# A change to a kernel

A Trainium2 kernel in Tile for eight cores. Each change is traced through the code before it is run; then its result is given, and at the end why.

## The inputs

From the reference program:

~~~python
kernel_name = 'mk_macaron_d2_jaxref_r8_ce9458'
~~~

The reference program's inputs, by name, type and shape, before any split over the cores:

~~~text
L0_attn_x: bfloat16 [2, 1024, 512]
L0_attn_w_qkv: bfloat16 [768, 512]
L0_attn_b_qkv: bfloat16 [768]
L0_attn_w_o: bfloat16 [512, 512]
L0_attn_b_o: bfloat16 [512]
L0_ffn_W: bfloat16 [512, 512]
L0_ffn_lora_A: bfloat16 [32, 512]
L0_ffn_lora_B: bfloat16 [512, 32]
L0_ffn_magnitude: bfloat16 [512]
L1_attn_w_qkv: bfloat16 [768, 512]
L1_attn_b_qkv: bfloat16 [768]
L1_attn_w_o: bfloat16 [512, 256]
L1_attn_b_o: bfloat16 [512]
L1_ffn_W_base: bfloat16 [512, 512]
L1_ffn_b_base: bfloat16 [512]
L1_ffn_W_router: bfloat16 [8, 512]
L1_ffn_lora_A: bfloat16 [8, 16, 512]
L1_ffn_lora_B: bfloat16 [8, 512, 16]
~~~

## The kernel

This version passes the check below. Parts that the changes do not touch are left out, as marked.

~~~python
import numpy as np
import ml_dtypes
import concourse.bass as bass
import concourse.tile as tile
from concourse import mybir
from concourse.libnrt import (
    PhysicalAddress,
    get_dma_mask_from_physical,
    logical_to_physical_core_id,
)
from concourse.kernels.custom_comms.operand import DstId, remote_transfer
BF = mybir.dt.bfloat16
F32 = mybir.dt.float32
U32 = mybir.dt.uint32
AF = mybir.ActivationFunctionType
ALU = mybir.AluOpType
NEG = -30000.0
SAFE = 70.0
def input_shard_spec():
    return {"L0_attn_x": ("core_a", None, None)}
def peers_of(arm):
    slot = arm.node_id_4 & 1
    rank = arm.logical % 8
    first = arm.logical - rank
    return rank, {
        r: logical_to_physical_core_id(first % 128 + r, slot, trn_type="TRN2")
        for r in range(8)
    }
# ... lines 29 to 44 left out
def split_mask(mask, n, limit=16):
    eng = [e for e in range(16) if mask >> e & 1][:limit]
    per = len(eng) // n
    return [sum(1 << e for e in eng[per * i : per * i + per]) for i in range(n)]
def constants():
# ... lines 50 to 76 left out
    parts = [swap, oneh, selk, selo, seld, np.ones((128, 128), np.float32), -np.tile(oneh, (1, 8)), blk, blk32, sel4]
# ... lines 78 to 98 left out
def kernel(tc, ins, outs):
# ... lines 100 to 108 left out
    PE, DVE, ACT, POOL = nc.tensor, nc.vector, nc.scalar, nc.gpsimd
    ET = mybir.EngineType
    sb = tc.tile_pool(name="sb", bufs=1)
    wk = tc.tile_pool(name="wk", bufs=2)
    pp = tc.tile_pool(name="pp", bufs=4)
    with sb as sb, wk as wk, pp as pp:
        def manual():
            return tc.manual_schedule(engines={ET.PE, ET.DVE, ET.Activation, ET.Pool})
        def banks():
            return tc.tile_pool(name="banks", bufs=7, space=bass.MemoryType.PSUM, reuse_waits="tile")
# ... lines 119 to 121 left out
        x0 = [sb.tile([128, 512], BF, name=f"x0_{t}") for t in range(2)]
# ... lines 123 to 127 left out
        def load(name, shape, src, eng=nc.sync, dt=BF):
            t = sb.tile(shape, dt, name=name)
            eng.dma_start(out=t[:], in_=src)
            return t
# ... lines 132 to 135 left out
        W0 = sb.tile([128, 4, 512], BF, name="W0")
# ... lines 137 to 140 left out
        Wq0 = sb.tile([128, 6, 512], BF, name="Wq0")
# ... lines 142 to 151 left out
        def row_bc(name):
            return ins[name].rearrange("(o d) -> o d", o=1).broadcast_to([128, 512])
# ... lines 154 to 159 left out
        B1 = sb.tile([128, 4, 8, 16], BF, name="B1")
# ... lines 161 to 174 left out
        ones = cst[:, 928:1056]
# ... lines 176 to 181 left out
        idle = sb.tile([128, 512], BF, name="idle")
        DVE.memset(idle[:], 0.0)
        def spin(o):
            PE.matmul(o, lhsT=idle[:, 0:128], rhs=idle[:], start=True, stop=True, skip_group_check=True)
        mhalf = sb.tile([128, 8], F32, name="mhalf")
        POOL.memset(mhalf[:], -0.5)
        warm = sb.tile([128, 1], F32, name="warm")
        ACT.activation(warm[:], mhalf[:, 0:1], AF.Exp)
        VO = sb.tile([128, 8, 8, 32], BF, name="VO")
        xall = sb.tile([128, 16, 512], BF, name="xall")
        def rstd_of(v, n=1):
            r = wk.tile([128, n], F32, name="rstd", tag="rstd", bufs=4)
            POOL.tensor_tensor(r[:], v, mhalf[:, 0:n], op=ALU.pow)
            return r
        def cp(eng, o, i, scale=None):
            if eng is ACT:
                ACT.activation(o, i, AF.Copy, scale=1.0 if scale is None else scale)
            elif scale is None:
                eng.tensor_copy(o, i)
            else:
                eng.tensor_scalar(o, i, scale, None, op0=ALU.mult)
        class X:
            def __init__(self, t, s):
                self.t, self.s = t, s
        def new_x(i):
            return X(
                [sb.tile([128, 512], F32, name=f"x{i}_{t}", tag=f"x_{t}", bufs=2) for t in range(2)],
                [sb.tile([128, 1], F32, name=f"xs{i}_{t}") for t in range(2)],
            )
        def centred(x, t):
            ns = wk.tile([128, 1], F32, name="ns", tag="ns")
            DVE.tensor_scalar(ns[:], x.s[t][:], -1.0, None, op0=ALU.mult)
            xc = wk.tile([128, 512], BF, name="xc", tag="xc")
            DVE.tensor_scalar(xc[:], x.t[t][:], 512.0, x.s[t][:], op0=ALU.mult, op1=ALU.subtract)
            q = wk.tile([128, 1], F32, name="q", tag="q")
            junk = wk.tile([128, 512], BF, name="junk", tag="junk")
            ACT.activation(junk[:], x.t[t][:], AF.Square, bias=ns[:], scale=512.0, accum_out=q[:])
            v = wk.tile([128, 1], F32, name="v", tag="v")
            POOL.tensor_scalar(v[:], q[:], 1.0 / 512.0, 1e-5 * 512.0 * 512.0, op0=ALU.mult, op1=ALU.add)
            return xc, rstd_of(v[:])
        def flipped(bank, xc, t):
            tp = bank("tp", BF)
            for k in range(4):
                PE.transpose(tp[:, 128 * k : 128 * k + 128], xc[:, 128 * k : 128 * k + 128], ident)
            xT = wk.tile([128, 4, 128], BF, name="xT", tag="xT")
            cp(DVE, xT[:], tp[:, 0:512].rearrange("p (k f) -> p k f", k=4))
            return xT
# ... lines 229 to 241 left out
        def norm_stats(x, t):
            ns = wk.tile([128, 1], F32, name="ns", tag="ns")
            DVE.tensor_scalar(ns[:], x.s[t][:], -1.0 / 512.0, None, op0=ALU.mult)
            q = wk.tile([128, 1], F32, name="q", tag="q")
            junk = wk.tile([128, 512], BF, name="junk", tag="junk")
            ACT.activation(junk[:], x.t[t][:], AF.Square, bias=ns[:], accum_out=q[:])
            v = wk.tile([128, 1], F32, name="v", tag="v")
            POOL.tensor_scalar(v[:], q[:], 1.0 / 512.0, 1e-5, op0=ALU.mult, op1=ALU.add)
            return ns, rstd_of(v[:])
        def normed_T(bank, keep, x, stats):
            hT = wk.tile([128, 4, 256], BF, name="hT", tag="hT", bufs=1)
            for t in range(2):
                h = wk.tile([128, 512], BF, name="h", tag="xc")
                DVE.tensor_scalar(h[:], x.t[t][:], stats[t][0][:], stats[t][1][:], op0=ALU.add, op1=ALU.mult)
                tp = bank("tp", BF)
                for k in range(4):
                    PE.transpose(tp[:, 128 * k : 128 * k + 128], h[:, 128 * k : 128 * k + 128], ident)
                keep(1)
                cp(ACT, hT[:, :, 128 * t : 128 * t + 128], tp[:, 0:512].rearrange("p (k f) -> p k f", k=4))
            return hT
        def proj(o, lhs, hT):
            for k in range(4):
                PE.matmul(o, lhsT=lhs(k), rhs=hT[:, k, :], start=k == 0, stop=k == 3)
        def slot(kb):
            return 2 * (kb % 4) + kb // 4
        def exchange(dst, src, pieces, stream):
            with tc.collective(replica_groups=[list(range(8))], shared_outs=[dst], sems=1, stream=stream) as cc:
                n_inc = 0
                for arm in tc.SwitchCoreId([ET.Pool], n=256):
# ... lines 271 to 289 left out
                    cc.remote_dma_fused(tr)
                cc.wait_inc(cc.sems[0], n_inc, acquire=[dst])
        with banks() as ps, manual():
            def bank(name, dt=F32):
                return ps.tile([128, 512 if dt == F32 else 1024], dt, name=name, tag="b")
            spun = ps.tile([128, 512], F32, name="spun", bufs=1)
            def keep(n):
                for _ in range(n):
                    spin(spun[:])
            keep(4)
            xin = X(x0, [sb.tile([128, 1], F32, name=f"xs0_{t}") for t in range(2)])
# ... lines 301 to 303 left out
            BT = sb.tile([32, 512], BF, name="BT")
            DVE.tensor_copy(BT[:], tp[0:32, 0:512])
            DVE.reduce_sum(xin.s[0][:], x0[0][:], axis=mybir.AxisListType.X)
            junk = wk.tile([128, 512], BF, name="junk", tag="junk")
            ACT.activation(junk[:], x0[1][:], AF.Copy, accum_out=xin.s[1][:])
            eff = sb.tile([128, 4, 512], BF, name="eff")
            ssq = sb.tile([128, 4], F32, name="ssq")
            xcs0 = []
            def eff_block(b):
                o = bank("eff")
                PE.matmul(o[:], lhsT=BT[:, 128 * b : 128 * b + 128], rhs=A0[:], start=True, stop=True)
                DVE.tensor_tensor(eff[:, b], o[:], W0[:, b], op=ALU.add)
                junk = wk.tile([128, 512], BF, name="junk", tag="junk")
                ACT.activation(junk[:], eff[:, b], AF.Square, accum_out=ssq[:, b : b + 1])
# ... lines 318 to 322 left out
            for t in range(2):
                xc0.append(wk.tile([128, 512], BF, name="xc", tag="xc"))
# ... lines 325 to 329 left out
            magT = sb.tile([128, 4], F32, name="magT")
            DVE.tensor_copy(magT[:], tpm[:, 0:4])
            r0 = []
            for t in range(2):
                q = wk.tile([128, 1], F32, name="q", tag="q")
                junk = wk.tile([128, 512], BF, name="junk", tag="junk")
                ACT.activation(junk[:], xc0[t][:], AF.Square, accum_out=q[:])
                v = wk.tile([128, 1], F32, name="v", tag="v")
# ... lines 338 to 340 left out
            WkT = sb.tile([128, 4, 3, 128], BF, name="WkT")
# ... lines 342 to 351 left out
            dg = [sb.tile([128, 128], BF, name=f"dg{b}") for b in range(4)]
            sW = sb.tile([128, 4], F32, name="sW")
# ... lines 354 to 356 left out
            WfT = sb.tile([128, 4, 512], BF, name="WfT")
# ... lines 358 to 380 left out
            WqT = sb.tile([128, 2, 4, 512], BF, name="WqT")
            def q_blocks(dst, src_of):
                v = dst.rearrange("p (h r s d) -> p h r s d", h=4, r=4, s=2)
                for blk in range(2):
                    for sw in range(2):
                        o = v[:, :, 2 * blk : 2 * blk + 2, sw, :]
                        PE.transpose(o.rearrange("p h r d -> p r h d"), src_of(blk), swap if sw else ident)
            def q_weights(gg, k2, tp, eng):
                for k in range(2):
                    q_blocks(
                        tp[:, 512 * k : 512 * k + 512],
                        lambda blk: Wq0[:, 2 * gg + blk, 256 * k2 + 128 * k : 256 * k2 + 128 * k + 128],
                    )
                cp(
                    eng,
                    WqT[:, gg, 2 * k2 : 2 * k2 + 2, :],
                    tp[:, 0:1024].rearrange("p (k f) -> p k f", k=2),
                )
# ... lines 399 to 402 left out
            bq0c = sb.tile([128, 6], BF, name="bq0c")
            DVE.tensor_copy(bq0c[:], tp[:, 0:6])
            kcol = sb.tile([128, 2], F32, name="kcol")
# ... lines 406 to 414 left out
            qrow = sb.tile([1, 1024], BF, name="qrow")
            ACT.copy(qrow[:], qtp[0:1, :])
            kn = sb.tile([128, 258], BF, name="kn")
            kt = [wk.tile([128, 256], F32, name=f"kt{a}", bufs=1) for a in range(2)]
            ksq = wk.tile([128, 256], BF, name="ksq", bufs=1)
# ... lines 420 to 428 left out
            vn = sb.tile([128, 2, 128], BF, name="vn")
            vo = bank("v")
            def v_proj(t):
                ot = vo[:, 128 * t : 128 * t + 128]
                for k in range(4):
                    PE.matmul(
                        ot,
                        lhsT=hT[:, k, 128 * t : 128 * t + 128],
                        rhs=WkT[:, k, 2, :],
                        start=k == 0 and t == 0,
                        stop=False,
                        skip_group_check=True,
                    )
                PE.matmul(ot, lhsT=ones[0:1, :], rhs=bv0[:], start=False, stop=t == 1, skip_group_check=True)
# ... lines 443 to 456 left out
            qcol = sb.tile([128, 8], F32, name="qcol")
# ... lines 458 to 468 left out
            qcs = sb.tile([128, 2], F32, name="qcs")
            DVE.tensor_scalar(qcs[:], qcol[:, 0:2], 32.0**-0.5, None, op0=ALU.mult)
            kg = sb.tile([128, 4, 258], BF, name="kg")
            exchange(kg[:], kn[:], lambda j: [(kn[:], kg[:, j])], "a")
            vg = sb.tile([128, 8, 128], BF, name="vg")
# ... lines 474 to 482 left out
            qT = sb.tile([128, 2, 4, 256], BF, name="qT")
            qok = sb.tile([128, 2, 4, 256], BF, name="qok")
            def q_proj(gg, o, h):
                proj(o, lambda k: WqT[:, gg, k, 128 * h : 128 * h + 128], hT)
                DVE.scalar_tensor_tensor(
                    qT[:, gg, h],
                    o,
                    qcol[:, 4 * gg + h : 4 * gg + h + 1],
                    tab[:, 2, :],
                    op0=ALU.add,
                    op1=ALU.mult,
                )
            flags = {}
            good = []
            def q_bound(o, qsq):
# ... lines 498 to 507 left out
                q2 = wk.tile([128, 2], F32, name="q2")
                DVE.reduce_max(q2[:], o[:, 0:16].rearrange("p (t h) -> p t h", t=2), axis=mybir.AxisListType.X)
                ok = wk.tile([128, 2], BF, name="ok")
                DVE.tensor_tensor(ok[:], q2[:], klim[:], op=ALU.is_le)
                return ok
            def safe_flag(gg, a, o, ok):
                for t in range(2):
                    PE.matmul(o, lhsT=ones, rhs=ok[:, t : t + 1], start=t == 0, stop=t == 1)
                f = sb.tile([128, 1], F32, name=f"flag{gg}{a}")
                DVE.tensor_scalar(f[:], o, 255.5, None, op0=ALU.is_ge)
                flags[gg, a] = f
            def flagged(gg, a):
                f = flags[gg, a]
                DVE.tensor_scalar(
                    qok[:, gg, 2 * a : 2 * a + 2], qT[:, gg, 2 * a : 2 * a + 2], f[:], None, op0=ALU.mult
                )
                if good:
                    g = wk.tile([1, 1], F32, name="good")
                    DVE.tensor_tensor(g[:], good[-1], f[0:1, :], op=ALU.mult)
                    good.append(g[:])
                else:
                    good.append(f[0:1, :])
            kall = sb.tile([128, 2, 1024], BF, name="kall")
            def expand(gg, c, o, eng):
                PE.matmul(
                    o[:].rearrange("p (k j m) -> p k j m", k=4, j=4),
                    lhsT=selk[:, gg, :],
                    rhs=kg[:, :, 0:256].rearrange("p j (k m) -> p k j m", k=8)[:, 4 * c : 4 * c + 4],
                    start=True,
                    stop=True,
                )
                cp(eng, kall[:, gg, 512 * c : 512 * c + 512], o[:])
            qsq0 = sb.tile([128, 2, 256], BF, name="qsq0")
# ... lines 541 to 544 left out
            k2 = wk.tile([128, 2], BF, name="k2", bufs=1)
# ... lines 546 to 556 left out
            kb8 = wk.tile([1, 8], F32, name="kb8", bufs=1)
            DVE.reduce_max(kb8[:], pk[0:1, 0:256].rearrange("p (i m) -> p i m", m=32), axis=mybir.AxisListType.X)
            expand(0, 0, bank("kx"), ACT)
            k64 = wk.tile([1, 8, 8], F32, name="k64", bufs=1)
            DVE.tensor_tensor(k64[:], prefix[:], kb8[:, None, :].broadcast_to([1, 8, 8]), op=ALU.mult)
            kpre = wk.tile([1, 8], BF, name="kpre", bufs=1)
            DVE.reduce_max(kpre[:], k64[:], axis=mybir.AxisListType.X)
            kpx = wk.tile([1, 8, 32], BF, name="kpx", bufs=1)
# ... lines 565 to 577 left out
            klim = sb.tile([128, 2], F32, name="klim")
# ... lines 579 to 583 left out
            x1b = [sb.tile([128, 512], F32, name=f"x1b_{t}", tag=f"xbb_{t}") for t in range(2)]
            for t in range(2):
                POOL.tensor_tensor(x1b[t][:], x1.t[t][:], bo0[:], op=ALU.add)
            Wop = sb.tile([128, 4, 2, 2, 4, 32], BF, name="Wop")
# ... lines 588 to 593 left out
            bbh = sb.tile([128, 512], F32, name="bbh")
            POOL.tensor_scalar(bbh[:], bb[:], 0.5, None, op0=ALU.mult)
        attnT = sb.tile([128, 4, 256], BF, name="attnT")
        WoT0 = sb.tile([128, 4, 512], BF, name="WoT0")
        WbT = sb.tile([128, 4, 512], BF, name="WbT")
        A1T = sb.tile([128, 4, 128], BF, name="A1T")
        RT = sb.tile([128, 4, 8], BF, name="RT")
        B1T = sb.tile([128, 512], BF, name="B1T")
        Wq1T = sb.tile([128, 4, 768], BF, name="Wq1T")
        Wo1T = sb.tile([128, 2, 512], BF, name="Wo1T")
        bq1c = sb.tile([128, 6], F32, name="bq1c")
        x2 = new_x(2)
        with tc.tile_pool(name="sc", bufs=3, space=bass.MemoryType.PSUM, reuse_waits="tile") as psc, tc.tile_pool(
            name="acc", bufs=1, space=bass.MemoryType.PSUM, reuse_waits="tile"
        ) as pac:
            mctx = manual()
            mctx.__enter__()
            def sc_tile():
                return psc.tile([128, 1024], F32, name="sc", tag="sc")
            def tp_tile(dt=BF):
                return pac.tile([128, 512 if dt == F32 else 1024], dt, name="tp", tag="tp")
            def prep(wt, src, nblk, ncol, scale=None):
                flat = wt[:].rearrange("p k f -> p (k f)")
                def piece(c0):
                    tp = tp_tile()
                    for c in range(8):
                        k, b = divmod(c0 + c, nblk)
                        PE.transpose(tp[:, 128 * c : 128 * c + 128], src(b, k), ident)
                    cp(DVE, flat[:, 128 * c0 : 128 * c0 + 1024], tp[:], scale)
                return [lambda c0=c0: piece(c0) for c0 in range(0, nblk * ncol, 8)]
            def col(w):
                return lambda b, k: w[:, b, 128 * k : 128 * k + 128]
            def prep_moe():
                tp = tp_tile()
                for k in range(4):
                    PE.transpose(tp[:, 128 * k : 128 * k + 128], A1[:, 128 * k : 128 * k + 128], ident)
                for b in range(4):
                    PE.transpose(
                        tp[:, 512 + 128 * b : 640 + 128 * b], B1[:, b].rearrange("p e r -> p (e r)"), ident
                    )
                DVE.tensor_copy(A1T[:], tp[:, 0:512].rearrange("p (k f) -> p k f", k=4))
                DVE.tensor_copy(B1T[:], tp[:, 512:1024])
            def prep_small():
                tp = tp_tile()
                for k in range(4):
                    PE.transpose(tp[:, 8 * k : 8 * k + 8], Rt[:, 128 * k : 128 * k + 128], ident[0:8, 0:8])
                PE.transpose(tp[:, 32:38], bq1[:], ident[0:6, 0:6])
                DVE.tensor_copy(RT[:], tp[:, 0:32].rearrange("p (k e) -> p k e", k=4))
                DVE.tensor_copy(bq1c[:], tp[:, 32:38])
            oks = {}
            def q_rest(gg, hs):
                o = tp_tile(F32)
                for n, h in enumerate(hs):
                    q_proj(gg, o[:, 256 * n : 256 * n + 256], h)
            def squares(gg, a):
                qsq = wk.tile([128, 2, 256], BF, name="qsq")
                v = qT[:, gg, 2 * a : 2 * a + 2]
                DVE.tensor_tensor(qsq[:], v, v, op=ALU.mult)
                oks[gg, a] = qsq
            def bound(gg, a):
                oks[gg, a] = q_bound(tp_tile(F32), oks[gg, a])
            def flag(gg, a):
                safe_flag(gg, a, tp_tile(F32)[:, 0:1], oks[gg, a][:])
                flagged(gg, a)
            bad = sb.tile([1, 1], mybir.dt.int32, name="bad")
            def is_bad():
                DVE.tensor_scalar(bad[:], good[-1], -1.0, 1.0, op0=ALU.mult, op1=ALU.add)
            def both(*fs):
                return lambda: [f() for f in fs]
# ... lines 663 to 695 left out
            def scores(s):
# ... lines 697 to 708 left out
                P = pp.tile([128, 4, 512], BF, name="P", tag="P")
# ... lines 710 to 717 left out
            def masked(s):
                gg, a, blocks, width = steps[s]
                for kb, o, nq in blocks:
                    v = Ps[s][:, :, o : o + 2 * nq].rearrange("p r (h n) -> p r h n", h=2)[:, :, :, 0:32]
                    DVE.tensor_tensor(v, v, mask01[:, None, None, :].broadcast_to([128, 4, 2, 32]), op=ALU.mult)
            def values(s):
                gg, a, blocks, width = steps[s]
                first = s % 5 == 0
                if first:
                    accs[gg, a] = pac.tile([128, 2, 256], F32, name="acc", tag="acc")
                acc = accs[gg, a]
                P = Ps.pop(s)
                for kb, o, nq in blocks:
                    for e in range(2):
                        for r in (0, 2, 1, 3):
                            PE.matmul(
                                acc[32 * r : 32 * r + 32, e, 32 * kb : 256],
                                lhsT=VO[:, slot(kb), 4 * gg + r, :],
                                rhs=P[:, r, o + e * nq : o + e * nq + nq],
                                start=first and e == 0,
                                stop=kb == 4 and e == 1,
                                skip_group_check=True,
                            )
            def heads_out(gg, a):
                aS = wk.tile([128, 2, 256], BF, name="aS", tag="aS")
                DVE.tensor_copy(aS[:], accs[gg, a][:])
                return aS
            def heads_last(gg, a, aS, nd):
                for part, sel in ((1, seld), (0, selo)):
                    for e in range(2):
                        PE.matmul(
                            nd[:, 256 * part : 256 * part + 256],
                            lhsT=sel[:, e, :],
                            rhs=aS[:, e, :],
                            start=part == 1 and e == 0,
                            stop=part == 0 and e == 1,
                            skip_group_check=True,
                        )
                for t in range(2):
                    rec = wk.tile([128, 128], F32, name="rec", tag="rec")
                    DVE.reciprocal(rec[:], nd[:, 256 + 128 * t : 384 + 128 * t])
                    DVE.tensor_tensor(
                        attnT[:, 2 * gg + a, 128 * t : 128 * t + 128], nd[:, 128 * t : 128 * t + 128], rec[:], op=ALU.mult
                    )
            def out_proj(op, ks):
                for t in range(2):
                    for k in ks:
                        PE.matmul(
                            op[:, 512 * t : 512 * t + 512],
                            lhsT=attnT[:, k, 128 * t : 128 * t + 128],
                            rhs=WoT0[:, k, :],
                            start=k == 0,
                            stop=k == 3,
                            skip_group_check=True,
                        )
            def heads_done(gg, a, aS, nd=None):
                nd = nd or tp_tile(F32)
                for t in range(2):
                    for e in range(2):
                        c = 256 + 8 * t + 4 * e
                        PE.matmul(
                            nd[:, c : c + 4],
                            lhsT=aS[:, e, 128 * t : 128 * t + 128],
                            rhs=sel4,
                            start=t == 0 and e == 0,
                            stop=t == 1 and e == 1,
                            skip_group_check=True,
                        )
                rec = wk.tile([128, 2, 2, 4], F32, name="rec", tag="rec0")
                DVE.reciprocal(rec[:].rearrange("p t e r -> p (t e r)"), nd[:, 256:272])
                rcx = wk.tile([128, 2, 4, 2, 16], BF, name="rcx")
                for t in range(2):
                    DVE.tensor_copy(
                        rcx[:, t], rec[:, t].rearrange("p e r -> p r e")[:, :, :, None].broadcast_to([128, 4, 2, 16])
                    )
                for t in range(2):
# ... lines 794 to 805 left out
                rex = wk.tile([128, 256], F32, name="rex")
# ... lines 807 to 809 left out
            for s in range(n_steps + 2):
                if s < n_steps:
                    scores(s)
                v = s - 2
                if pend is not None:
                    heads_done(*pend)
                    pend = None
                if extras and (v < 5 or v % 5):
                    extras.pop(0)()
                if v >= 0:
                    values(v)
# ... lines 821 to 823 left out
                if 0 <= s - 1 < n_steps:
                    masked(s - 1)
            assert not extras
            op = sc_tile()
            out_proj(op, range(3))
# ... lines 829 to 831 left out
            with tc.If(bad_v > 0, preferred_fallthrough_block=True, label="exact0"):
                for gg in range(2):
                    for a in range(2):
                        aS = wk.tile([128, 2, 256], BF, name="aS", tag="aS")
                        for e in range(2):
                            accf = tp_tile(F32)
                            for i in range(8):
                                n = 128 * (i + 1)
                                sc = sc_tile()
                                for c in range(0, n, 512):
                                    w = min(512, n - c)
                                    for r in range(4):
                                        rr = slice(32 * r, 32 * r + 32)
                                        PE.matmul(
                                            sc[rr, c : c + w],
                                            lhsT=qT[rr, gg, 2 * a + e, 32 * i : 32 * i + 32],
                                            rhs=kall[rr, gg, c : c + w],
                                            start=True,
                                            stop=False,
                                            skip_group_check=True,
                                        )
                                for r in range(4):
                                    rr = slice(32 * r, 32 * r + 32)
                                    PE.matmul(
                                        sc[rr, 128 * i : n],
                                        lhsT=oneh[rr, :],
                                        rhs=maskL[rr, :],
                                        start=False,
                                        stop=True,
                                        skip_group_check=True,
                                    )
                                nm = wk.tile([128, 1], F32, name="nm")
                                DVE.reduce_max(nm[:], sc[:, 0:n], axis=mybir.AxisListType.X)
                                DVE.tensor_scalar(nm[:], nm[:], -1.0, None, op0=ALU.mult)
                                P = pp.tile([128, 2048], BF, name="Pf", tag="P")
                                ACT.activation(P[:, 0:n], sc[:, 0:n], AF.Exp, bias=nm[:])
                                pt = psc.tile([128, 2048], BF, name="scb", tag="sc")
# ... lines 869 to 872 left out
                                PT = pp.tile([128, 2048], BF, name="PTf", tag="P")
                                DVE.tensor_copy(PT[:, 0:n], pt[:, 0:n])
                                for kb in range(i + 1):
                                    for r in range(4):
                                        PE.matmul(
                                            accf[32 * r : 32 * r + 32, 32 * i : 32 * i + 32],
                                            lhsT=VO[:, slot(kb), 4 * gg + r, :],
                                            rhs=PT[:, 128 * kb + 32 * r : 128 * kb + 32 * r + 32],
                                            start=i == 0 and kb == 0,
                                            stop=i == 7 and kb == 7,
                                            skip_group_check=True,
                                        )
# ... lines 885 to 887 left out
            with manual():
                out_proj(op, [3])
                xc2 = []
                for t in range(2):
# ... lines 892 to 894 left out
                    )
                    xc2.append(centred(x2, t))
        def moe(bank, keep, x, xcs, xn, post=None):
            T2 = range(2)
            nxt = []
            xb = [wk.tile([128, 512], F32, name="xb", tag="xb") for t in T2]
# ... lines 901 to 905 left out
            for t in T2:
                lgs.append(bank("lg")[:, 0:8])
                for k in range(4):
                    PE.matmul(lgs[t], lhsT=xTs[t][:, k, :], rhs=RT[:, k, :], start=k == 0, stop=k == 3)
                hAs.append(bank("hA")[:, 0:128])
                for k in range(4):
                    PE.matmul(hAs[t], lhsT=A1T[:, k, :], rhs=xTs[t][:, k, :], start=k == 0, stop=k == 3)
            def tiles(name, shape, dt=F32):
                return [wk.tile(shape, dt, name=name, tag=name) for t in T2]
# ... lines 915 to 928 left out
            for t in T2:
                DVE.max(m8[t][:], lgs[t])
                DVE.tensor_tensor(d2[t][:], m8[t][:, 1:2], m8[t][:, 0:1], op=ALU.subtract)
                DVE.max_index(i8[t][:], m8[t][:], lgs[t])
# ... lines 933 to 937 left out
                DVE.scalar_tensor_tensor(w8[t][:], oh[t][:, 1], e2[t][:], oh[t][:, 0], op0=ALU.mult, op1=ALU.add)
                DVE.reciprocal(s1[t][:], s1[t][:])
                DVE.tensor_scalar(
                    w[t][:], w8[t][:, :, None].broadcast_to([128, 8, 16]), s1[t][:], None, op0=ALU.mult
                )
            for t in T2:
                ys.append(bank("y"))
                for k in range(4):
                    PE.matmul(ys[t][:], lhsT=xTs[t][:, k, :], rhs=WbT[:, k, :], start=k == 0, stop=False)
# ... lines 947 to 951 left out
            for t in T2:
                PE.matmul(ys[t][:], lhsT=u[t][:], rhs=B1T[:], start=False, stop=True)
                if xn.s is None:
                    DVE.scalar_tensor_tensor(xn.t[t], ys[t][:], xcs[t][1][:], xb[t][:], op0=ALU.mult, op1=ALU.add)
                else:
                    DVE.scalar_tensor_tensor(
                        xn.t[t][:], ys[t][:], xcs[t][1][:], xb[t][:], op0=ALU.mult, op1=ALU.add, accum_out=xn.s[t][:]
                    )
                    nxt.append(post(xn, t))
            return nxt
        with banks() as ps, manual():
            def bank(name, dt=F32):
                return ps.tile([128, 512 if dt == F32 else 1024], dt, name=name, tag="b")
            spun = ps.tile([128, 512], F32, name="spun", bufs=1)
            def keep(n):
                for _ in range(n):
                    spin(spun[:])
# ... lines 969 to 974 left out
            k1n = sb.tile([128, 2, 256], BF, name="k1n")
# ... lines 976 to 979 left out
            v1n = sb.tile([128, 2, 256], BF, name="v1n")
            o = bank("v1")
            for t in range(2):
                ot = o[:, 256 * t : 256 * t + 256]
                for k in range(4):
                    PE.matmul(
                        ot,
                        lhsT=h1T[:, k, 128 * t : 128 * t + 128],
                        rhs=Wq1T[:, k, 512:768],
                        start=k == 0 and t == 0,
                        stop=False,
                        skip_group_check=True,
                    )
                PE.matmul(ot, lhsT=ones[0:1, :], rhs=bv1[:], start=False, stop=t == 1, skip_group_check=True)
            ACT.copy(v1n[:], o[:].rearrange("p (t f) -> p t f", t=2))
            k1g = sb.tile([128, 4, 2, 256], BF, name="k1g")
            exchange(k1g[:], k1n[:], lambda j: [(k1n[:], k1g[:, j])], "c")
            V1 = sb.tile([128, 8, 256], BF, name="V1")
            exchange(
                V1[:],
                v1n[:],
                lambda j: [
                    (v1n[32 * i : 32 * i + 32], V1[32 * j : 32 * j + 32, 2 * i : 2 * i + 2]) for i in range(4)
                ],
                "d",
            )
            q1T = sb.tile([128, 2, 256], BF, name="q1T")
            for b in range(2):
                o = bank("q1")
                proj(o[:, 0:256], lambda k: Wq1T[:, k, 128 * b : 128 + 128 * b], h1T)
                DVE.tensor_scalar(q1T[:, b], o[:, 0:256], bq1c[:, b : b + 1], None, op0=ALU.add)
            keep(4)
            x4b = [sb.tile([128, 512], F32, name=f"x4b_{t}", tag=f"xbb_{t}") for t in range(2)]
            for t in range(2):
                POOL.tensor_tensor(x4b[t][:], x4.t[t][:], bo1[:], op=ALU.add)
            kall1 = sb.tile([128, 2, 1024], BF, name="kall1")
            for hh in range(2):
                DVE.tensor_copy(
                    kall1[:, hh].rearrange("p (k j m) -> p j k m", k=8, j=4),
                    k1g[:, :, hh].rearrange("p j (k m) -> p j k m", k=8),
                )
        attn1T = sb.tile([128, 2, 256], BF, name="attn1T")
        mx = sb.tile([128, 2, 8, 2], F32, name="mx")
        mxc = sb.tile([128, 2, 8], F32, name="mxc")
        sd = sb.tile([128, 2, 256], BF, name="sd")
        x5 = new_x(5)
        with tc.tile_pool(name="sc1", bufs=1, space=bass.MemoryType.PSUM, reuse_waits="tile") as psc, manual():
            def row_max(hh, i, c):
                sc = psc.tile([128, 512], F32, name="smax", tag="smax", bufs=2)
                n = min(512, 128 * (i + 1) - 512 * c)
                diag = 128 * i - 512 * c
                for r in range(4):
                    PE.matmul(
                        sc[32 * r : 32 * r + 32, 0:n],
                        lhsT=q1T[32 * r : 32 * r + 32, hh, 32 * i : 32 * i + 32],
                        rhs=kall1[32 * r : 32 * r + 32, hh, 512 * c : 512 * c + n],
                        start=True,
                        stop=diag >= 512,
                        skip_group_check=True,
                    )
                for r in range(4) if diag < 512 else ():
                    PE.matmul(
                        sc[32 * r : 32 * r + 32, diag : diag + 128],
# ... lines 1043 to 1047 left out
                    )
                o = mx[:, hh, i, c : c + 1] if i >= 4 else mxc[:, hh, i : i + 1]
                DVE.reduce_max(o, sc[:, 0:n], axis=mybir.AxisListType.X)
            def shifts(hh, kbs):
                lo, hi = kbs[-1], kbs[0] + 1
                if hi > 4:
                    l4 = max(lo, 4)
                    DVE.tensor_tensor(mxc[:, hh, l4:hi], mx[:, hh, l4:hi, 0], mx[:, hh, l4:hi, 1], op=ALU.max)
                DVE.tensor_tensor(
                    sd[:, hh].rearrange("p (i m) -> p i m", i=8)[:, lo:hi],
                    negh[:, lo:hi],
                    mxc[:, hh, lo:hi, None].broadcast_to([128, hi - lo, 32]),
                    op=ALU.mult,
                )
            acc = psc.tile([128, 512], F32, name="acc", tag="acc")
            den = psc.tile([128, 512], F32, name="den", tag="den")
            def scores1(hh, kbs):
                o, blocks = 0, []
                for kb in kbs:
                    nq = 256 - 32 * kb
                    blocks.append((kb, o, nq))
                    o += nq
                width = o
                scs = psc.tile([128, 4, 512], F32, name="sc", tag="sc")
                for kb, o, nq in blocks:
                    for what in range(3):
                        for r in range(4):
                            rr = slice(32 * r, 32 * r + 32)
                            if what == 0:
                                l, q, w = kall1[rr, hh, 128 * kb : 128 * kb + 128], q1T[rr, hh, 32 * kb : 256], nq
                            elif what == 1:
                                l, q, w = ones[rr, 0:128], sd[rr, hh, 32 * kb : 256], nq
                            else:
                                l, q, w = maskL[rr, :], oneh[rr, :], 32
                            PE.matmul(
                                scs[:, r, o : o + w],
                                lhsT=l,
                                rhs=q,
                                start=what == 0,
                                stop=what == 2,
                                skip_group_check=True,
                            )
                P = pp.tile([128, 4, 512], BF, name="P1", tag="P")
                for rp in range(2):
                    ACT.activation(
                        P[:, 2 * rp : 2 * rp + 2, 0:width], scs[:, 2 * rp : 2 * rp + 2, 0:width], AF.Exp
                    )
                return P, blocks
            def values1(hh, P, blocks):
                for kb, o, nq in blocks:
                    for dst in (acc, den):
                        for r in range(4):
                            dd = 128 * hh + 32 * r
                            PE.matmul(
                                dst[32 * r : 32 * r + 32, 256 * hh + 32 * kb : 256 * hh + 256],
                                lhsT=V1[:, slot(kb), dd : dd + 32] if dst is acc else ones[:, 0:32],
                                rhs=P[:, r, o : o + nq],
                                start=hh == 0 and kb == 7,
                                stop=hh == 1 and kb == 0,
                                skip_group_check=True,
                            )
            def normalise(hh, t):
                c = slice(256 * hh + 128 * t, 256 * hh + 128 * t + 128)
                rec = wk.tile([128, 128], F32, name="rec1", tag="rec")
                DVE.reciprocal(rec[:], den[:, c])
                DVE.tensor_tensor(attn1T[:, hh, 128 * t : 128 * t + 128], acc[:, c], rec[:], op=ALU.mult)
            groups = ([7, 6, 5], [4, 3, 2], [1, 0])
            maxima = []
            for hh in range(2):
                for kbs in groups:
                    for i in kbs:
                        for c in range(i // 4 + 1):
                            last = i == kbs[-1] and c == i // 4
                            maxima.append((hh, i, c, kbs if last else None))
            def next_max(n):
                for _ in range(n):
                    hh, i, c, last = maxima.pop(0)
                    row_max(hh, i, c)
                    if last is not None:
                        shifts(hh, last)
            got = {}
            plan = [
                (8, None, (0, 0)),
                (3, (0, 0), (0, 1)),
                (3, (0, 1), (0, 2)),
                (4, (0, 2), None),
                (2, None, (1, 0)),
                (3, (1, 0), (1, 1)),
                (1, (1, 1), (1, 2)),
            ]
            for n, v, s in plan:
                next_max(n)
                if v is not None:
                    values1(v[0], *got.pop(v))
                if s is not None:
                    got[s] = scores1(s[0], groups[s[1]])
            assert not maxima
            for t in range(2):
                normalise(0, t)
            values1(1, *got.pop((1, 2)))
            ops = [psc.tile([128, 512], F32, name="op", tag="smax", bufs=2) for t in range(2)]
            xc5 = []
            for t in range(2):
                PE.matmul(
                    ops[t][:], lhsT=attn1T[:, 0, 128 * t : 128 * t + 128], rhs=Wo1T[:, 0, :], start=True, stop=False
                )
            for t in range(2):
                normalise(1, t)
            for t in range(2):
                PE.matmul(
                    ops[t][:], lhsT=attn1T[:, 1, 128 * t : 128 * t + 128], rhs=Wo1T[:, 1, :], start=False, stop=True
                )
                DVE.scalar_tensor_tensor(
                    x5.t[t][:], ops[t][:], 1.0, x4b[t][:],
                    op0=ALU.mult, op1=ALU.add, accum_out=x5.s[t][:],
                )
                xc5.append(centred(x5, t))
        with banks() as ps, manual():
            def bank(name, dt=F32):
                return ps.tile([128, 512 if dt == F32 else 1024], dt, name=name, tag="b")
            spun = ps.tile([128, 512], F32, name="spun", bufs=1)
            def keep(n):
                for _ in range(n):
                    spin(spun[:])
            x6 = [sb.tile([128, 512], BF, name=f"x6_{t}") for t in range(2)]
            every = [xall[:, 8 * t : 8 * t + 8, :] for t in range(2)]
            def send():
                with tc.collective(
                    replica_groups=[list(range(8))], shared_outs=[xall[:]], sems=2, stream="e"
                ) as cc:
                    for t in range(2):
# ... lines 1179 to 1194 left out
~~~

## The check

Each version is built for the chip and then run in the instruction-level simulator with its race detector on. The run must end, and the outputs must be finite and agree with the reference within bounds. A version can fail by a data race, a semaphore race, a deadlock, NaN or inf, wrong values, a read of memory that it has not written, or a refusal by the build. The simulator fills memory that was never written with NaN and refuses most reads of bytes that still belong to an earlier tile. Tile gives a tile its slot at its first write; tiles of one tag take their slots in the order in which the code first writes them, while other ready work may be reordered; a deadlock over slots is found when the kernel is built.

## Change 1, to the kernel above

~~~diff
--- before.py
+++ after.py
@@ -1059,24 +1059,23 @@
                     mxc[:, hh, lo:hi, None].broadcast_to([128, hi - lo, 32]),
                     op=ALU.mult,
                 )
-            acc = psc.tile([128, 512], F32, name="acc", tag="acc")
-            den = psc.tile([128, 512], F32, name="den", tag="den")
-            def scores1(hh, kbs):
+            accs1, begun = {}, {}
+            def scores1(hh, lo, hi):
                 o, blocks = 0, []
-                for kb in kbs:
-                    nq = 256 - 32 * kb
-                    blocks.append((kb, o, nq))
-                    o += nq
+                for kb in range(hi):
+                    q0 = 32 * max(lo, kb)
+                    blocks.append((kb, o, q0, 32 * hi - q0))
+                    o += 32 * hi - q0
                 width = o
                 scs = psc.tile([128, 4, 512], F32, name="sc", tag="sc")
-                for kb, o, nq in blocks:
-                    for what in range(3):
+                for kb, o, q0, nq in blocks:
+                    for what in range(3 if kb >= lo else 2):
                         for r in range(4):
                             rr = slice(32 * r, 32 * r + 32)
                             if what == 0:
-                                l, q, w = kall1[rr, hh, 128 * kb : 128 * kb + 128], q1T[rr, hh, 32 * kb : 256], nq
+                                l, q, w = kall1[rr, hh, 128 * kb : 128 * kb + 128], q1T[rr, hh, q0 : q0 + nq], nq
                             elif what == 1:
-                                l, q, w = ones[rr, 0:128], sd[rr, hh, 32 * kb : 256], nq
+                                l, q, w = ones[rr, 0:128], sd[rr, hh, q0 : q0 + nq], nq
                             else:
                                 l, q, w = maskL[rr, :], oneh[rr, :], 32
                             PE.matmul(
@@ -1084,7 +1083,7 @@
                                 lhsT=l,
                                 rhs=q,
                                 start=what == 0,
-                                stop=what == 2,
+                                stop=what == (2 if kb >= lo else 1),
                                 skip_group_check=True,
                             )
                 P = pp.tile([128, 4, 512], BF, name="P1", tag="P")
@@ -1094,27 +1093,32 @@
                     )
                 return P, blocks
             def values1(hh, P, blocks):
-                for kb, o, nq in blocks:
-                    for dst in (acc, den):
+                begun.setdefault(hh, 0)
+                if hh not in accs1:
+                    accs1[hh] = psc.tile([128, 2, 256], F32, name="acc", tag="acc", bufs=2)
+                for kb, o, q0, nq in blocks:
+                    for part in range(2):
                         for r in range(4):
                             dd = 128 * hh + 32 * r
                             PE.matmul(
-                                dst[32 * r : 32 * r + 32, 256 * hh + 32 * kb : 256 * hh + 256],
-                                lhsT=V1[:, slot(kb), dd : dd + 32] if dst is acc else ones[:, 0:32],
+                                accs1[hh][32 * r : 32 * r + 32, part, q0 : q0 + nq],
+                                lhsT=ones[:, 0:32] if part else V1[:, slot(kb), dd : dd + 32],
                                 rhs=P[:, r, o : o + nq],
-                                start=hh == 0 and kb == 7,
-                                stop=hh == 1 and kb == 0,
+                                start=begun[hh] == 0,
+                                stop=begun[hh] == 35,
                                 skip_group_check=True,
                             )
+                        begun[hh] += 1
             def normalise(hh, t):
-                c = slice(256 * hh + 128 * t, 256 * hh + 128 * t + 128)
+                c = slice(128 * t, 128 * t + 128)
                 rec = wk.tile([128, 128], F32, name="rec1", tag="rec")
-                DVE.reciprocal(rec[:], den[:, c])
-                DVE.tensor_tensor(attn1T[:, hh, 128 * t : 128 * t + 128], acc[:, c], rec[:], op=ALU.mult)
-            groups = ([7, 6, 5], [4, 3, 2], [1, 0])
+                DVE.reciprocal(rec[:], accs1[hh][:, 1, c])
+                DVE.tensor_tensor(attn1T[:, hh, c], accs1[hh][:, 0, c], rec[:], op=ALU.mult)
+            spans = {0: ((0, 4), (4, 6), (6, 8)), 1: ((6, 8), (4, 6), (0, 4))}
             maxima = []
             for hh in range(2):
-                for kbs in groups:
+                for lo, hi in spans[hh]:
+                    kbs = list(range(hi - 1, lo - 1, -1))
                     for i in kbs:
                         for c in range(i // 4 + 1):
                             last = i == kbs[-1] and c == i // 4
@@ -1127,32 +1131,38 @@
                         shifts(hh, last)
             got = {}
             plan = [
-                (8, None, (0, 0)),
-                (3, (0, 0), (0, 1)),
-                (3, (0, 1), (0, 2)),
-                (4, (0, 2), None),
-                (2, None, (1, 0)),
-                (3, (1, 0), (1, 1)),
-                (1, (1, 1), (1, 2)),
+                (6, "S", 0, 0),
+                (1, "V", 0, 0),
+                (2, "S", 0, 1),
+                (2, "V", 0, 1),
+                (3, "S", 0, 2),
+                (2, "V", 0, 2),
+                (2, "S", 1, 0),
+                (2, "N", 0, 0),
+                (0, "V", 1, 0),
+                (1, "S", 1, 1),
+                (2, "N", 0, 1),
+                (0, "V", 1, 1),
+                (1, "S", 1, 2),
+                (0, "N", 1, 1),
+                (0, "V", 1, 2),
             ]
-            for n, v, s in plan:
+            for n, what, hh, g in plan:
                 next_max(n)
-                if v is not None:
-                    values1(v[0], *got.pop(v))
-                if s is not None:
-                    got[s] = scores1(s[0], groups[s[1]])
-            assert not maxima
-            for t in range(2):
-                normalise(0, t)
-            values1(1, *got.pop((1, 2)))
+                if what == "S":
+                    got[hh, g] = scores1(hh, *spans[hh][g])
+                elif what == "V":
+                    values1(hh, *got.pop((hh, g)))
+                else:
+                    normalise(hh, g)
+            assert not maxima and not got
             ops = [psc.tile([128, 512], F32, name="op", tag="smax", bufs=2) for t in range(2)]
             xc5 = []
             for t in range(2):
                 PE.matmul(
                     ops[t][:], lhsT=attn1T[:, 0, 128 * t : 128 * t + 128], rhs=Wo1T[:, 0, :], start=True, stop=False
                 )
-            for t in range(2):
-                normalise(1, t)
+            normalise(1, 0)
             for t in range(2):
                 PE.matmul(
                     ops[t][:], lhsT=attn1T[:, 1, 128 * t : 128 * t + 128], rhs=Wo1T[:, 1, :], start=False, stop=True
~~~

### Trace

1. The hunks, in order.
 - PSUM tiles `acc` and `den` go; the dicts `accs1` and `begun` come.
 - `scores1(hh, lo, hi)` walks key blocks `range(hi)` for query blocks lo..hi-1. It touches `scs`, `q1T`, `sd`, the loop over `what`, and the stop flag.
 - `values1` takes one `[128, 2, 256]` F32 tile per hh (tag `acc`, `bufs=2`): part 0 is the numerator, part 1 the denominator. The start and stop flags come from a counter.
 - `normalise` reads both halves of that tile.
 - `groups` becomes `spans`, with a different order for hh 1.
 - `plan` gets 15 entries of kind S, V and N. The tail keeps only `normalise(1, 0)`.

2. PSUM space. `acc` is 2*256*4 = 2048 bytes, one bank, times 2. `smax` is 2 banks. `sc` is 4*512*4 = 8192 bytes, 4 banks, in a pool of `bufs=1`. The total is 8 banks. The old form was 2 + 1 + 1 + 4, also 8, so it fits.

3. Score widths. Does any block list pass the 512 columns of a bank?
 - Span (0,4): 128 + 96 + 64 + 32 = 320.
 - Span (4,6): kb 0..4 give 64 each (320), kb 5 gives 32, so 352.
 - Span (6,8): kb 0..6 give 448, kb 7 gives 32, so 480.
 All stay in bank r of `scs`. The offsets are contiguous, so every column in `0:width` that `AF.Exp` reads was written.

4. Mask and coverage. For kb < lo every query block lies after the key block, and `range(2)` leaves out the mask. For kb >= lo, `q0 = 32 * kb`, so the 32 masked columns at `o` are the diagonal, as in the old form. In span (4,6), kb 4 has q0 128 and nq 64, and kb 5 has q0 160 and nq 32. Each query block i gets kb 0..i exactly once over the spans, which is the old set of pairs.

5. Flags inside `scs`. Each block starts with `what == 0`, which by the Trainium skill's PSUM page clears the written-bits of the whole bank on the quadrants written, but not the data. Does that spoil a block still open? Bank r sees block kb's matmuls for what 0, 1 and possibly 2 before block kb+1 begins, so earlier blocks are finished and keep their data. Row tile r writes only bank r, so no two row tiles meet in one bank within a call. A later call reuses the slot and is ordered after the exps that read it.

6. Counter in `values1`. `begun[hh] += 1` stands in the `part` loop, after the four r. The blocks are 4 + 6 + 8 = 18, times 2 parts = 36, so the values run 0..35.
 - At 0 (first block, part 0) all four r have `start=True`, each on its own quadrant of the bank. The whole 2 KiB bank's bits are cleared there, the denominator half included.
 - At 1 (part 1) start is False. The bits in columns 256.. are clear, so the matmul overwrites.
 - Would a later start wipe a partial sum? No: start is True only at 0.
 - For hh 0, span (0,4) begins with kb 0 over queries 0..127, which overwrites; kb 1 over 32..127 adds. Span (4,6) begins with kb 0 over 128..191, whose bits are still clear, and overwrites.
 - For hh 1 the first write covers 192..255 and clears the bits of the whole bank. The spans (4,6) and (0,4) then overwrite fresh columns and accumulate.
 - Stop falls on 35, the last part-1 write. The skill says `last_mm` has no observable effect, and the calls carry `skip_group_check=True`.

7. Operands of the values matmul. `V1[:, slot(kb), dd : dd + 32]` is 128 by 32, `ones[:, 0:32]` likewise, and the output is 32 partitions at 32r. `rhs=P[:, r, o : o + nq]` lies within `width`. The condition `if part` puts ones on the denominator and V on the numerator, and `normalise` takes the reciprocal of index 1 and multiplies index 0. They agree. The product has one PSUM input and one SBUF input, and the reciprocal has one PSUM input, so the one-PSUM-input limit holds.

8. Maxima. For hh 0 the spans give 4 (i 3..0, one c each), 4 (i 5,4, two c each) and 4 (i 7,6); for hh 1 they give 4, 4, 4. The total is 24. `shifts` fires after each span's last maximum: for [3,2,1,0], lo=0 and hi=4, so the `hi > 4` branch is skipped and `mxc` already holds the values. For [5,4], l4=4 and hi=6, and both c of `mx` are written for 4 and 5.

9. Plan against the shifts. Is `sd` ever read before it is written? Running totals at each S:
 - S(0,0) at 6, needs 4.
 - S(0,1) at 9, needs 8.
 - S(0,2) at 14, needs 12.
 - S(1,0) at 18, needs 16.
 - S(1,1) at 21, needs 20.
 - S(1,2) at 24, needs 24.
 S(1,2) is exact, and `next_max(n)` runs before the S. The sum of the plan is 24 and all six `got` entries are popped, so the assert holds. The shift slices written are exactly those that S reads, `q0 : 32*hi` with q0 >= 32*lo.

10. Timing of the normalises. N(0,0) and N(0,1) follow V(0,2), so all of hh 0 is complete. N(1,1) follows V(1,1): columns 128..255 come from spans (6,8) and (4,6), both done. It reads parts 0 and 1 at `128:256` only, so it does not touch the unwritten columns 0..127. `normalise(1, 0)` follows V(1,2).

11. Bank conflict. N(1,1) has VectorE reading a bank that V(1,2) then writes from TensorE at other columns. Can they collide? Both touch the same tile, and Tile orders any same-bank pair of two engines within a tensor, so V(1,2) waits for the read. The hardware allows reading midway through a group when synchronised, per the PSUM page. N(0,t) reads the hh 0 tile while V(1,0) writes the other slot, another bank.

12. Slots and deadlock. `acc` has two slots and two tiles, so no reuse. `sc` has one slot: each S is separated from the next by the exps of the previous one, which need nothing later. `smax` rotates over 2. The `ops` tiles are first written after the last maximum's reduce, which precedes them in program order. `P1` tiles live for one S-V pair, with 4 slots. `rec` has two slots and each is freed by the product. Every wait points backwards in program order.

13. Tail. The `attn1T[:, 0]` halves are written by N(0,0) and N(0,1) before the first `ops` matmuls. For hh 1, t=0 comes from `normalise(1, 0)` and t=1 from N(1,1), both before their readers. `row_max` has lines left out, but the change does not touch them and its calls cover the same (hh, i, c).

14. Weighing. No fault found. The riskiest new access is N(1,1), which reads `accs1[1][:, 1, 128:256]` before the last span. It closes by `spans[1]` being `((6, 8), (4, 6), (0, 4))` and by the same-tile bank ordering. The next riskiest is the single start at `begun[hh] == 0` covering both halves, and it holds because the tile is exactly one bank. The forecast is a pass.

Verdict before the run: it passes the check (chance of passing: 93 in 100).

### Result

The version passed the check.

## Why change 1 passed

A near version read memory that it had not written, or went out of bounds:

~~~text
concourse.bass_interp.WorkerFailure: Worker process crashed during simulation: 3 (exit code 1), 5 (exit code 1), 6 (exit code 1), 7 (exit code 1), 8 (exit code 1)
Worker 3 raised RuntimeError: Attempt to read data for sbuf tensor sd_5469 (id: 470) accessed memory that's partially uninitialized
(The other workers' errors are in this exception's `raised`, and on stderr.)
~~~

From that version to this one (the hunks that bear on the fault; 3 others are left out):

~~~diff
--- before.py
+++ after.py
@@ -1060,21 +1060,21 @@
                     op=ALU.mult,
                 )
-            accs1 = {}
-            def scores1(hh, kbs):
+            accs1, begun = {}, {}
+            def scores1(hh, lo, hi):
                 o, blocks = 0, []
-                for kb in kbs:
-                    nq = 256 - 32 * kb
-                    blocks.append((kb, o, nq))
-                    o += nq
+                for kb in range(hi):
+                    q0 = 32 * max(lo, kb)
+                    blocks.append((kb, o, q0, 32 * hi - q0))
+                    o += 32 * hi - q0
                 width = o
                 scs = psc.tile([128, 4, 512], F32, name="sc", tag="sc")
-                for kb, o, nq in blocks:
-                    for what in range(3):
+                for kb, o, q0, nq in blocks:
+                    for what in range(3 if kb >= lo else 2):
                         for r in range(4):
                             rr = slice(32 * r, 32 * r + 32)
                             if what == 0:
-                                l, q, w = kall1[rr, hh, 128 * kb : 128 * kb + 128], q1T[rr, hh, 32 * kb : 256], nq
+                                l, q, w = kall1[rr, hh, 128 * kb : 128 * kb + 128], q1T[rr, hh, q0 : q0 + nq], nq
                             elif what == 1:
-                                l, q, w = ones[rr, 0:128], sd[rr, hh, 32 * kb : 256], nq
+                                l, q, w = ones[rr, 0:128], sd[rr, hh, q0 : q0 + nq], nq
                             else:
                                 l, q, w = maskL[rr, :], oneh[rr, :], 32
@@ -1113,8 +1115,9 @@
                 DVE.reciprocal(rec[:], accs1[hh][:, 1, c])
                 DVE.tensor_tensor(attn1T[:, hh, c], accs1[hh][:, 0, c], rec[:], op=ALU.mult)
-            groups = ([1, 0], [4, 3, 2], [7, 6, 5])
+            spans = {0: ((0, 4), (4, 6), (6, 8)), 1: ((6, 8), (4, 6), (0, 4))}
             maxima = []
             for hh in range(2):
-                for kbs in groups:
+                for lo, hi in spans[hh]:
+                    kbs = list(range(hi - 1, lo - 1, -1))
                     for i in kbs:
                         for c in range(i // 4 + 1):
@@ -1129,18 +1132,18 @@
             got = {}
             plan = [
-                (4, "S", 0, 0),
-                (2, "V", 0, 0),
-                (1, "S", 0, 1),
+                (6, "S", 0, 0),
+                (1, "V", 0, 0),
+                (2, "S", 0, 1),
                 (2, "V", 0, 1),
-                (4, "S", 0, 2),
+                (3, "S", 0, 2),
                 (2, "V", 0, 2),
-                (1, "S", 1, 0),
-                (3, "N", 0, 0),
+                (2, "S", 1, 0),
+                (2, "N", 0, 0),
                 (0, "V", 1, 0),
-                (0, "S", 1, 1),
+                (1, "S", 1, 1),
                 (2, "N", 0, 1),
                 (0, "V", 1, 1),
-                (3, "S", 1, 2),
-                (0, "N", 1, 0),
+                (1, "S", 1, 2),
+                (0, "N", 1, 1),
                 (0, "V", 1, 2),
             ]
@@ -1148,5 +1151,5 @@
                 next_max(n)
                 if what == "S":
-                    got[hh, g] = scores1(hh, groups[g])
+                    got[hh, g] = scores1(hh, *spans[hh][g])
                 elif what == "V":
                     values1(hh, *got.pop((hh, g)))
~~~

The weakest place is the read of the shift tile in `scores1`, because the spans of hh 0 now start with the low query blocks, whose shifts come first. The rule, from the message and the check, is that bytes must be written before they are read.

The near version called `scores1(hh, groups[g])` with `[1, 0]` first, while still reading `sd[rr, hh, 32 * kb : 256]`. Its first plan entry ran 4 maxima: blocks 1 and 0, then both chunks of block 4. Only `shifts` for blocks 0 and 1 had run, so columns 0 to 63 of `sd` for hh 0 were written, but kb 1 read 32 to 255. The message calls `sd_5469` partially uninitialized; it does not name the instruction, so this first call is the likely reader.

This version reads `sd[rr, hh, q0 : q0 + nq]`, which ends at `32 * hi` and starts no lower than `32 * lo`. It runs 6 maxima before S(0,0), which needs 4. The later totals at S are 9, 14, 18, 21 and 24 against needs of 8, 12, 16, 20 and 24.

The original kernel also read to column 255, but its groups ran from block 7 down, so the higher shifts already existed.

The trace in hindsight. The forecast was right. Step 9 decided it: it matched every S against the maxima it needs and limited the reads to the span's own columns, which is where the near version failed. Recounted: 24 maxima, widths 320, 352 and 480, 18 blocks and 36 counter values, 8 banks. The pass settles, in the simulator, the partial read of N(1,1), the single start covering both halves, and the slot order. Step 13 leaned on `row_max`, partly left out but untouched. Step 11 rests on Tile's same-bank ordering; the chip was not run.

To carry over. When a causal loop is reordered so that low query blocks come first, check that each score read ends at the last query block whose shift is already written, and total the plan's producer counts at every consumer.
